# A change to a kernel

A Trainium2 kernel in raw Bass. Each change is traced through the code before it is run; then its result is given, and at the end why.

## The inputs

From the reference program:

~~~python
kernel_name = 'mk_hybrid_d1_jaxref_r8_3efc69'
~~~

The reference program's inputs, by name, type and shape:

~~~text
L0_attn_a_x: float32 [16, 256, 128]
L0_attn_a_Wq: float32 [128, 128]
L0_attn_a_bq: float32 [128]
L0_attn_a_Wk: float32 [128, 128]
L0_attn_a_bk: float32 [128]
L0_attn_a_Wv: float32 [128, 128]
L0_attn_a_bv: float32 [128]
L0_attn_a_Wo: float32 [128, 128]
L0_attn_a_bo: float32 [128]
L0_attn_a_nrope_freq: float32 [1]
L0_attn_b_attn_w: float32 [384, 128]
L0_attn_b_attn_b: float32 [384]
L0_attn_b_out_w: float32 [128, 128]
L0_attn_b_out_b: float32 [128]
L0_ffn_w1_w: float32 [512, 128]
L0_ffn_w1_s: float32 [512]
L0_ffn_w2_w: float32 [512, 128]
L0_ffn_w2_s: float32 [512]
L0_ffn_h1_w: float32 [512, 512]
L0_ffn_h1_s: float32 [512]
L0_ffn_h2_w: float32 [512, 512]
L0_ffn_h2_s: float32 [512]
L0_ffn_w3_w: float32 [128, 512]
L0_ffn_w3_s: float32 [128]
~~~

## The kernel

This version passes the check below. Parts that the changes do not touch are left out, as marked.

~~~python
from contextlib import ExitStack
import concourse.bass as bass
import numpy as np
from concourse import mybir
F32 = mybir.dt.float32
F32R = mybir.dt.float32r
BF16 = mybir.dt.bfloat16
I32 = mybir.dt.int32
ALU = mybir.AluOpType
ACT = mybir.ActivationFunctionType
AX = mybir.AxisListType
P = 128
B, T, E = 16, 256, 128
# ... lines 14 to 16 left out
BLOCKS = B * T // TOK
# ... lines 18 to 28 left out
GROUPS = 4
QUART = P // GROUPS
SCALE_B = DB**-0.5
MASKED = -1e30
# ... lines 33 to 50 left out
def is_block(b, t):
    return isinstance(b.t, int) and b.t == t
def build(nc, io):
    ctx = ExitStack()
    with ctx:
        scope = [ctx]
        def sb(name, shape, dt=F32):
            return scope[-1].enter_context(nc.sbuf_tensor(name, shape, dt))
        def sem(name):
            return ctx.enter_context(nc.semaphore(name))
        banks5 = ctx.enter_context(nc.psum_tensor("banks5", [P, 5, 512], F32))
# ... lines 62 to 95 left out
        def pool_constants(pool):
# ... lines 97 to 100 left out
            nc.gpsimd.affine_select(out=ident[:, :], in_=ident[:, :], compare_op=ALU.not_equal, fill=1.0,
                                    base=0, pattern=[[-1, P]], channel_multiplier=1).then_inc(s_const, 1)
        CONSTANTS = 4
        class Norm:
# ... lines 105 to 127 left out
                for s in range(TILES):
                    nc.vector.tensor_scalar(xn[:, s, :], X[:, bass.ds(TILES * t + s, 1), :], mv[:, s, 0:1],
                                            rstd[:, s:s + 1], ALU.subtract, ALU.mult).then_inc(self.xn, 1)
            def dve_shift(self, dve, b):
                dve.wait_ge(self.rstd, b.t + 1)
                dve.wait_ge(self.xn, TILES * b.t)
                nc.vector.scalar_tensor_tensor(out=shift[:, :], in0=mv[:, :, 0], scalar=-1.0, in1=rstd[:, :],
                                               op0=ALU.mult, op1=ALU.mult).then_inc(self.shift, 1)
            def act_apply(self, act, b):
                t = b.t
                act.wait_ge(self.shift, t - 1)
                act.wait_ge(self.read, t)
                for s in range(TILES):
                    nc.scalar.activation(xn[:, s, :], X[:, bass.ds(TILES * t + s, 1), :], ACT.Identity,
                                         bias=shift[:, s:s + 1], scale=rstd[:, s:s + 1]).then_inc(self.xn, 1)
            def pool(self, pool, b):
                t = b.t
                pool.wait_ge(self.moments, TILES * (t + 1))
                nc.gpsimd.tensor_tensor(veps[:, :], mv[:, :, 1], eps_t[:, :], ALU.add).then_inc(self.veps, 1)
                pool.wait_ge(self.veps, t + 1)
                pool.wait_ge(self.xn, TILES * t)
                nc.gpsimd.tensor_tensor(rstd[:, :], veps[:, :], mhalf[:, :], ALU.pow).then_inc(self.rstd, 1)
            def pe(self, pe, b, bank):
                pe.wait_ge(self.xn, TILES * (b.t + 1))
                for s in range(TILES):
                    last = nc.tensor.transpose(bank[:, s * P:(s + 1) * P], xn[:, s, :], ident[:, :])
                last.then_inc(self.read, 1)
            def dve_free(self, dve):
                dve.wait_ge(self.read, BLOCKS)
        def mm(out, lhsT, rhs, start=True, stop=True):
            return nc.tensor.matmul(out, lhsT, rhs, start=start, stop=stop)
        def project(bank, w, xT):
            return mm(bank[:, :], w, xT)
        def token_major(bank, xT, w):
            for s in range(TILES):
                last = mm(bank[:, s * P:(s + 1) * P], xT[:, s * P:(s + 1) * P], w)
            return last
        def tiles_of(bank):
            return bank[:, :].rearrange("p (s e) -> p s e", s=TILES)
        def wait(engine, semaphore, value):
            if not isinstance(value, int) or value > 0:
                engine.wait_ge(semaphore, value)
        LAST = BLOCKS - 1
        FIRST_BLOCK, SECOND_BLOCK = Block(0, 0), Block(0, 1)
        LAST_BLOCK = Block(BLOCKS // 2 - 1, 1)
        def run_inner(engine, body):
            last = BLOCKS // 2 - 1
            with engine.Fori(0, last - 1) as i:
                body(engine, Block(i, 1), True, True, True)
                body(engine, Block(i + 1, 0), True, True, True)
            body(engine, Block(last - 1, 1), True, True, True)
# ... lines 179 to 185 stand in the diff
        o_dram = nc.dram_tensor("b_o_dram", (GROUPS, P, TOK), F32)
        inv_dram = nc.dram_tensor("b_inv_dram", (HB, TOK), F32)
        s_wB = sem("b_weights_loaded")
        s_cp = sem("b_masks_ready")
        s_cr = sem("b_constant_rows_made")
        s_i = sem("b_constant_rows_stored")
        constant_rows = sb("b_constant_rows", [DB, 2, TOK])
# ... lines 193 to 206 stand in the diff
            for i in range(2):
                for which, dram in enumerate((q_dram, k_dram)):
                    sp.dma_start(dram[i].ap()[:, SLOTS - 1].rearrange("h d t -> d h t"),
                                 constant_rows[:, which:which + 1, :].to_broadcast([DB, HB, TOK])).then_inc(s_i, 16)
        def attention_a(link):
            wA = sb("wA", [P, 6, E])
            WQ, WQR, WK, WKR, WV, WO = range(6)
            C = sb("cosines", [P, T])
            S = sb("sines", [P, T])
            qT = [sb(f"a_qT{i}", [P, TOK]) for i in range(2)]
            kT = [sb(f"a_kT{i}", [P, TOK]) for i in range(2)]
            v = [sb(f"a_v{i}", [P, TILES, E]) for i in range(2)]
            turned = sb("a_turned", [P, TOK])
            straight = sb("a_straight", [P, TOK])
            prob = [sb(f"a_prob{i}", [P, HA, 2, T]) for i in range(SEQS)]
            probT = [sb(f"a_probT{i}", [P, 2, T]) for i in range(HA)]
            mx = [sb(f"a_mx{i}", [P, HA, 2]) for i in range(SEQS)]
            nm = [sb(f"a_nm{i}", [P, HA, 2]) for i in range(SEQS)]
            total = [sb(f"a_total{i}", [P, HA, 2]) for i in range(SEQS)]
            inv = [sb(f"a_inv{i}", [P, HA, 2]) for i in range(SEQS)]
            oT = sb("a_oT", [P, TOK])
            tab = [sb(f"a_tab{i}", [P, T]) for i in range(4)]
            tcol = sb("a_tcol", [P, 8])
            posi = sb("a_posi", [P, T], I32)
            misc = banks[0:2]
            y_bank = banks[2]
            score = banks5[:, 3:5, :]
            pT_bank = [banks3[:, 0, :], banks3[:, 1, :]]
            o_bank = banks3[:, 2, :]
            norm = Norm("a")
            s_w = sem("a_weights_loaded")
            s_tab = sem("a_table_steps_pool")
            s_tabd = sem("a_table_steps_dve")
            s_taba = sem("a_table_steps_act")
            s_tr = sem("a_rope_tables_ready")
            s_xT = sem("a_xnT_ready")
            s_q = sem("a_q_product")
            s_qr = sem("a_q_rotated_product")
            s_k = sem("a_k_product")
            s_kr = sem("a_k_rotated_product")
            s_v = sem("a_v_product")
            s_st = sem("a_rope_straight")
            s_tu = sem("a_rope_turned")
            s_ro = sem("a_rope_added")
            s_vr = sem("a_v_ready")
            s_sc = sem("a_scores")
            s_mx = sem("a_max")
            s_nm = sem("a_negative_max")
            s_ex = sem("a_exponentials")
            s_in_ = sem("a_inverse_total")
            s_no = [sem(f"a_probabilities_normalised{h}") for h in range(HA)]
            s_pt = [sem(f"a_probabilities_transposed{h}") for h in range(HA)]
            s_pc = [sem(f"a_probabilities_copied{h}") for h in range(HA)]
            s_pv = sem("a_values_weighted")
            s_oc = sem("a_outputs_copied")
            s_y = sem("a_projected")
            s_bo = sem("a_bias_added_to_x")
            s_done = sem("a_x_updated")
            def sp_program(sp):
                sp.dma_start(wA[:, :, :], io["wA"].rearrange("p (w e) -> p w e", e=E)).then_inc(s_w, 16)
                sp.dma_start(X[:, TILES:2 * TILES, :], x_dram[:, TILES:2 * TILES, :]).then_inc(s_x1, 16)
                sp.dma_start(rows[:, :, :], io["rows"].rearrange("p (r e) -> p r e", e=E)).then_inc(s_in, 16)
                for n in (FIRST_BLOCK, SECOND_BLOCK):
                    ffn["sp_piece"](sp, n, True)
                sp.dma_start(X[:, 2 * TILES:, :], x_dram[:, 2 * TILES:, :]).then_inc(s_x2, 16)
            UNITS = SEQS * HA
            def pool_tables(pool):
                nc.gpsimd.iota(posi[:, :], pattern=[[1, T]], base=0, channel_multiplier=0).then_inc(s_tab, 1)
                pool.wait_ge(s_cols, 16)
                pool.wait_ge(s_tabd, 3)
                nc.gpsimd.tensor_tensor(tcol[:, 3:4], tcol[:, 2:3], col("exponent"), ALU.pow).then_inc(s_tab, 1)
            def act_tables(act):
                act.wait_ge(s_cols, 16)
                nc.scalar.activation(tcol[:, 0:1], col("freq"), ACT.Exp, scale=-1.0).then_inc(s_taba, 1)
                act.wait_ge(s_tabd, 6)
                nc.scalar.activation(tab[1][:, :], tab[0][:, :], ACT.Sin).then_inc(s_taba, 1)
                nc.scalar.activation(tab[2][:, :], tab[3][:, :], ACT.Sin).then_inc(s_taba, 1)
            def dve_tables(dve):
                dve.wait_ge(s_taba, 1)
                nc.vector.tensor_scalar_add(tcol[:, 1:2], tcol[:, 0:1], 1.0).then_inc(s_tabd, 1)
                dve.wait_ge(s_tabd, 1)
                nc.vector.reciprocal(tcol[:, 4:5], tcol[:, 1:2]).then_inc(s_tabd, 1)
                dve.wait_ge(s_tabd, 2)
                nc.vector.tensor_scalar(tcol[:, 2:3], tcol[:, 4:5], SDT_L, MIN_L * BASE_FREQUENCY,
                                        ALU.mult, ALU.add).then_inc(s_tabd, 1)
            def dve_angles(dve):
                dve.wait_ge(s_tab, 2)
                nc.vector.tensor_copy(tab[1][:, :], posi[:, :]).then_inc(s_tabd, 1)
                dve.wait_ge(s_tabd, 4)
                nc.vector.tensor_scalar(tab[2][:, :], tab[1][:, :], tcol[:, 3:4], float(ANGLE_STEP / 2),
                                        ALU.mult, ALU.mult).then_inc(s_tabd, 1)
                dve.wait_ge(s_tabd, 5)
                nc.vector.tensor_scalar_min(tab[0][:, :], tab[2][:, :], BELOW_PI)
                nc.vector.tensor_scalar(tab[3][:, :], tab[2][:, :], -1.0, float(np.pi / 2),
                                        ALU.mult, ALU.add).then_inc(s_tabd, 1)
            def dve_products(dve):
                dve.wait_ge(s_taba, 3)
                dve.wait_ge(s_cols, 16)
                nc.vector.tensor_tensor(tab[0][:, :], tab[1][:, :], tab[2][:, :], ALU.mult).then_inc(s_tabd, 1)
                nc.vector.tensor_tensor(tab[3][:, :], tab[1][:, :], tab[1][:, :], ALU.mult).then_inc(s_tabd, 1)
                dve.wait_ge(s_tabd, 8)
                nc.vector.tensor_scalar(S[:, :], tab[0][:, :], col("sign"), 2.0, ALU.mult, ALU.mult).then_inc(s_tr, 1)
                nc.vector.tensor_scalar(tab[1][:, :], tab[3][:, :], col("spatial"), -2.0,
                                        ALU.mult, ALU.mult).then_inc(s_tabd, 1)
                dve.wait_ge(s_tabd, 9)
                nc.vector.tensor_scalar_add(C[:, :], tab[1][:, :], 1.0).then_inc(s_tr, 1)
            def pe_T(pe, n):
                pe.wait_ge(s_tu, 2 * n.t)
                norm.pe(pe, n, misc[0])
            def pe_proj(pe, n, which):
                t = n.t
                xT = xnT[n.odd][:, :]
                if which == "q":
                    pe.wait_ge(s_xT, t + 1)
                    pe.wait_ge(s_vr, t)
                    project(misc[1], wA[:, WQ, :], xT).then_inc(s_q, 1)
                elif which == "qr":
                    pe.wait_ge(s_xT, t + 1)
                    project(misc[0], wA[:, WQR, :], xT).then_inc(s_qr, 1)
                elif which == "k":
                    pe.wait_ge(s_st, 2 * t + 1)
                    project(misc[1], wA[:, WK, :], xT).then_inc(s_k, 1)
                elif which == "kr":
                    pe.wait_ge(s_tu, 2 * t + 1)
                    project(misc[0], wA[:, WKR, :], xT).then_inc(s_kr, 1)
                elif which == "v":
                    pe.wait_ge(s_st, 2 * t + 2)
                    token_major(misc[1], xT, wA[:, WV, :]).then_inc(s_v, 1)
            def pe_scores(pe, b, s):
# ... lines 336 to 338 left out
                for qt in range(2):
                    for h in range(HA):
                        at = slice(DA * h, DA * (h + 1))
                        last = mm(score[:, h, qt * T:(qt + 1) * T],
                                  qT[b.odd][at, s * T + qt * P:s * T + (qt + 1) * P],
                                  kT[b.odd][at, s * T:(s + 1) * T])
                last.then_inc(s_sc, 1)
            def pe_probT(pe, b, s, h):
                pe.wait_ge(s_no[h], SEQS * b.t + s + 1)
                wait(pe, s_pc[h], SEQS * b.t + s)
                for kc in range(2):
                    for qt in range(2):
                        last = nc.tensor.transpose(pT_bank[h][:, kc * T + qt * P:kc * T + (qt + 1) * P],
                                                   prob[s][:, h, qt, kc * P:(kc + 1) * P], ident[:, :])
                last.then_inc(s_pt[h], 1)
            def pe_pv(pe, b, s):
# ... lines 355 to 359 left out
                for kc in range(2):
                    for h in range(HA):
                        at = slice(DA * h, DA * (h + 1))
                        last = mm(o_bank[at, s * T:(s + 1) * T], v[b.odd][:, 2 * s + kc, at], probT[h][:, kc, :],
                                  start=kc == 0, stop=kc == 1)
                last.then_inc(s_pv, 1)
# ... lines 366 to 399 left out
            def pe_program(pe):
# ... lines 401 to 403 left out
                norm.pe(pe, b0, misc[0])
# ... lines 405 to 433 left out
            def act_xT(act, n):
                act.wait_ge(norm.read, n.t + 1)
                nc.scalar.activation(xnT[n.odd][:, :], misc[0][:, :], ACT.Copy).then_inc(s_xT, 1)
            def act_exp(act, b, s):
                act.wait_ge(s_nm, SEQS * b.t + s + 1)
                for h in range(HA):
                    wait(act, s_pt[h], SEQS * (b.t - 1) + s + 1)
                    for qt in range(2):
                        last = nc.scalar.activation(prob[s][:, h, qt, :], score[:, h, qt * T:(qt + 1) * T], ACT.Exp,
                                                    bias=nm[s][:, h, qt:qt + 1], scale=SCALE_A,
                                                    accum_out=total[s][:, h, qt:qt + 1])
                    last.then_inc(s_ex, 1)
# ... lines 446 to 450 left out
            def act_normalise(act, b, s):
                act.wait_ge(s_in_, SEQS * b.t + s + 1)
                act.wait_ge(s_ex, UNITS * b.t + HA * (s + 1))
                for qt in range(2):
                    last = nc.scalar.activation(prob[s][:, 1, qt, :], prob[s][:, 1, qt, :], ACT.Copy,
                                                scale=inv[s][:, 1, qt:qt + 1])
                last.then_inc(s_no[1], 1)
# ... lines 458 to 511 left out
            def dve_rope(dve, n, which):
                t = n.t
                k = which in ("k", "kr")
                if which in ("q", "k"):
                    dve.wait_ge(s_k if k else s_q, t + 1)
                    dve.wait_ge(s_ro, 2 * t + k)
                    nc.vector.scalar_tensor_tensor(
                        out=as_seqs(straight[:, :]), in0=as_seqs(misc[1][:, :]), scalar=col("bk" if k else "bq"),
                        in1=C[:, :].unsqueeze(1).to_broadcast([P, SEQS, T]), op0=ALU.add, op1=ALU.mult).then_inc(s_st, 1)
                else:
                    dve.wait_ge(s_kr if k else s_qr, t + 1)
                    nc.vector.scalar_tensor_tensor(
                        out=as_seqs(turned[:, :]), in0=as_seqs(misc[0][:, :]), scalar=col("bkr" if k else "bqr"),
                        in1=S[:, :].unsqueeze(1).to_broadcast([P, SEQS, T]), op0=ALU.add, op1=ALU.mult).then_inc(s_tu, 1)
            def dve_v(dve, n):
                dve.wait_ge(s_v, n.t + 1)
                nc.vector.tensor_tensor(v[n.odd][:, :, :], tiles_of(misc[1]), row4("bv"), ALU.add).then_inc(s_vr, 1)
# ... lines 529 to 538 left out
            def dve_normalise(dve, b, s):
                dve.wait_ge(s_in_, SEQS * b.t + s + 1)
                for qt in range(2):
                    last = nc.vector.tensor_scalar_mul(prob[s][:, 0, qt, :], prob[s][:, 0, qt, :],
                                                       inv[s][:, 0, qt:qt + 1])
                last.then_inc(s_no[0], 1)
# ... lines 545 to 591 left out
                norm.dve_stats(dve, b0)
                dve_angles(dve)
                norm.dve_apply(dve, b0, True)
                dve_products(dve)
                dve.wait_ge(s_x1, 16)
                norm.dve_stats(dve, b1)
                dve.wait_ge(s_tr, 2)
                dve_rope(dve, b0, "q")
                dve_rope(dve, b0, "qr")
                norm.dve_apply(dve, b1, False)
                dve_rope(dve, b0, "k")
                dve_rope(dve, b0, "kr")
                dve.wait_ge(s_in, 16)
                dve_v(dve, b0)
                ffn["dve_scales"](dve)
                dve.wait_ge(s_x2, 16)
                dve_max(dve, b0, 0)
                dve_negate(dve, b0, 0)
                dve_rope(dve, b1, "q")
                dve_rope(dve, b1, "qr")
                for n in (b0, b1):
                    ffn["beside"]["dve"](dve, n)
                dve_body(dve, b0, False, True, True)
                run_inner(dve, dve_body)
                nxt = link["next"]
                dve_inverse(dve, LAST_BLOCK, 0)
                dve_normalise(dve, LAST_BLOCK, 0)
                dve_max(dve, LAST_BLOCK, 1)
                dve_negate(dve, LAST_BLOCK, 1)
                nxt["norm"].dve_stats(dve, b1)
                dve_update(dve, LAST_BLOCK.after(-1))
                dve_inverse(dve, LAST_BLOCK, 1)
                dve_normalise(dve, LAST_BLOCK, 1)
                nxt["norm"].dve_apply(dve, b1, False)
                for c in range(KC):
                    nxt["dve_gate"](dve, b0, c)
                    if c == 0:
                        nxt["dve_xlo"](dve, b1)
            def dve_tail(dve, c):
                if c == 0:
                    dve_update(dve, LAST_BLOCK, o_bank)
            def pool_rope(pool, n, k):
                pool.wait_ge(s_st, 2 * n.t + k + 1)
                pool.wait_ge(s_tu, 2 * n.t + k + 1)
                nc.gpsimd.tensor_tensor((kT if k else qT)[n.odd][:, :], straight[:, :], turned[:, :],
                                        ALU.add).then_inc(s_ro, 1)
            def pool_body(pool, b, before, one, two):
                if two:
                    norm.pool(pool, b.after(2))
                else:
                    link["next"]["norm"].pool(pool, FIRST_BLOCK)
# ... lines 643 to 648 stand in the diff
                    pool_rope(pool, b.after(2), 0)
                if is_block(b, 0):
                    ffn["beside"]["pool"](pool, b.after(2))
            def pool_program(pool):
                b0, b1 = Block(0, 0), Block(0, 1)
                norm.pool(pool, b0)
                pool_b_constants(pool)
                norm.pool(pool, b1)
                pool_rope(pool, b0, 0)
                pool_rope(pool, b0, 1)
                for n in (b0, b1):
                    ffn["beside"]["pool"](pool, n)
                pool_rope(pool, b1, 0)
                pool.wait_ge(s_in, 16)
                pool_body(pool, b0, False, True, True)
                run_inner(pool, pool_body)
                nxt = link["next"]
                nc.gpsimd.tensor_tensor(xblk(LAST), xblk(LAST), row4("bo"), ALU.add).then_inc(s_bo, 1)
                nxt["norm"].pool(pool, b1)
                for c in range(KC):
                    nxt["pool_hlo"](pool, b0, c)
            return Stage(done=s_done, sp=sp_program, act_tables=act_tables, act=act_program, dve_tables=dve_tables,
                         dve=dve_program, dve_tail=dve_tail, pool_tables=pool_tables, pool=pool_program, pe=pe_program,
                         pe_last=pe_last, pe_tail=pe_tail, act_tail=lambda act, c: None, pool_tail=lambda pool, c: None)
        ffn = {}
        GENERAL = ((0, 0), (0, 1), (1, 0))
        WHOLE = ((0, 0), (0, 1))
        def ffn_weights():
            whi = sb("whi", [P, WCOLS], F32R)
            wlo = sb("wlo", [P, WCOLS], F32R)
            piece = 704
            stage = sb("w_stage", [P, 2, piece])
            s_w = [sem(f"f_weights_loaded{i}") for i in range(2)]
            s_hi = sem("f_weights_hi")
            s_lo = sem("f_weights_lo")
            sc = sb("f_scales", [P, 2, KC])
            s_sc = sem("f_scales_ready")
            n = WCOLS // piece
            some = sb("f_lo_in_piece", [P, WCOLS // piece])
            some_row = sb("f_lo_in_row", [P, 1])
            ones = sb("f_ones", [P, 1])
            flag = sb("f_lo_anywhere", [1, 1], I32)
            s_sm = sem("f_lo_counted")
            s_cnt = sem("f_lo_summed")
            s_all = sem("f_lo_total")
            s_flag = sem("f_lo_flag_ready")
            def sp_piece(sp, b, fresh):
                if not fresh:
                    sp.wait_ge(s_sm, b.t - 1)
                sp.dma_start(stage[:, b.odd, :], io["wF"][:, bass.ds(piece * b.t, piece)]).then_inc(s_w[b.odd], 16)
            def sp_split(sp):
# ... lines 700 to 727 left out
            def pe_total(pe):
                pe.wait_ge(s_cnt, 1)
                pe.wait_ge(s_sc, 3)
                mm(banks[1][0:1, 0:1], some_row[:, :], ones[:, :]).then_inc(s_all, 1)
# ... lines 732 to 738 left out
        def feed_forward(layer, link):
# ... lines 740 to 767 left out
            def product(out, w, x, kcs, sl, parts):
                terms = [(w[i][:, kc, sl], x[j][kc]) for kc in range(kcs) for i, j in parts]
                for n, (l, r) in enumerate(terms):
                    last = mm(out, l, r, start=n == 0, stop=n == len(terms) - 1)
                return last
            def pe_gate(pe, n, c, parts, pair=None):
# ... lines 774 to 783 left out
                sl = slice(c * P, (c + 1) * P)
                product(a_bank[slot][:, :], ffn["w1"], x, 1, sl, parts)
                product(b_bank[slot][:, :], ffn["w2"], x, 1, sl, parts).then_inc(s_ab, 1)
            def pe_hidden(pe, b, second, parts, beside=None):
# ... lines 788 to 791 left out
                for c in range(KC):
                    pe.wait_ge(s_ghi[c % 2], 4 * t + 2 * second + c // 2)
                    for kc in range(KC):
                        if c == 0:
                            pe.wait_ge(ready[kc % 2], (4 * t if second else 2 * t) + kc // 2 + 1)
                        for n, (i, j) in enumerate(parts):
                            last = mm(z_bank[c % 2], w[i][:, kc, c * P:(c + 1) * P], x[j][:, kc, :],
                                      start=kc == 0 and n == 0, stop=kc == KC - 1 and n == len(parts) - 1)
                    last.then_inc(s_z, 1)
                    if beside:
                        beside(c)
            def pe_down(pe, b, parts):
                t = b.t
                for kc in range(KC):
                    pe.wait_ge(s_glo[kc % 2], 4 * t + 2 + kc // 2 + 1)
                    for n, (i, j) in enumerate(parts):
                        last = mm(y_bank, ffn["w3"][i][:, kc, :], (g2hi, g2lo)[j][:, kc, :],
                                  start=kc == 0 and n == 0, stop=kc == KC - 1 and n == len(parts) - 1)
                last.then_inc(s_y, 1)
            def pe_yT(pe, b):
                pe.wait_ge(s_ys, b.t + 1)
                for s in range(TILES):
                    last = nc.tensor.transpose(y_bank[:, s * P:(s + 1) * P], yT[:, s * P:(s + 1) * P], ident[:, :])
                last.then_inc(s_yt, 1)
# ... lines 816 to 846 left out
            def pe_tail(pe, parts, at):
                if at == 0:
                    pe.wait_ge(s_done, LAST)
# ... lines 850 to 967 left out
            def pool_body(pool, b, before, one, two):
# ... lines 969 to 980 left out
                for c in range(KC):
                    if nxt or not is_block(b, LAST) or c < KC - 1:
# ... lines 983 to 995 left out
        def attention_b(link):
            WQ, WK, WV, WO = range(4)
            REP = 2 * DB
# ... lines 999 to 1002 left out
            seg = sb("b_segment_max", [P, GROUPS, SEQS, GROUPS, 3])
            mx = [sb(f"b_max{i}", [P, SEQS, 2, GROUPS, PAIRS]) for i in range(HALVES)]
            nmT = [sb(f"b_negative_max{i}", [2 * GROUPS, TOK], F32R) for i in range(HALVES)]
            o_sb = sb("b_o", [P, GROUPS, TOK])
# ... lines 1007 to 1012 left out
            misc = banks[0]
            first_pass = banks5[:, 1:5, :]
# ... lines 1015 to 1029 left out
            s_ml = [[sem(f"b_max_rows_loaded{half}_{i}") for i in range(2)] for half in range(HALVES)]
            s_p2 = sem("b_second_scores")
            s_ex = sem("b_exponentials")
            s_ms = sem("b_masked")
            s_turn = sem("b_mask_turn")
            s_pv = sem("b_values_weighted")
            s_pv0 = sem("b_values_weighted_first_pair")
            s_oc = sem("b_output_copied")
            s_os = sem("b_output_stored")
            s_inv = sem("b_inverse_denominator")
            s_ol = sem("b_output_loaded")
            s_is = sem("b_inverse_stored")
            s_il = sem("b_inverse_loaded")
            s_on = sem("b_output_normalised")
            s_y = sem("b_projected")
            s_bo = sem("b_bias_added_to_x")
            s_done = sem("b_x_updated")
            STEPS = SEQS * GROUPS
            UNITS = STEPS * PAIRS
            HALF = STEPS // HALVES
            MAX1_AT, T_AT, Q_AT, K_AT, V_AT, MAX0_AT, OUT_AT = 0, 1, 2, 3, 4, 5, 6
            INVERSE_AT = 2
            GATE_AT = {2: 0, 4: 1, 6: 2}
            HEAD_PAIR = 1
            LOADS = 16 * 2
            STORES = 16 * 6
            def group(n):
                return n // SEQS, n % SEQS
            def rows_of(j):
                return slice(QUART * j, QUART * (j + 1))
            def pe_T(pe, n):
                norm.pe(pe, n, misc)
            def pe_q(pe, n):
                pe.wait_ge(s_xT, n.t + 1)
                project(misc, wB[:, WQ, :], xnT[n.odd][:, :]).then_inc(s_q, 1)
            def pe_k(pe, n):
                pe.wait_ge(s_lo, 2 * n.t + 1)
                project(misc, wB[:, WK, :], xnT[n.odd][:, :]).then_inc(s_k, 1)
            def pe_v(pe, n):
                token_major(misc, xnT[n.odd], wB[:, WV, :]).then_inc(s_v, 1)
            def pe_out(pe, b, bank=misc):
                pe.wait_ge(s_on, b.t + 2)
                token_major(bank, oTn, wB[:, WO, :]).then_inc(s_y, 1)
            def pe_first(pe, m, n):
                g, s = group(n)
                if n % HALF == 0:
                    pe.wait_ge(s_ld[n // HALF][m.odd], LOADS * (m.pair + 1))
                at = s * T
                q, k = qs[m.odd], ks[m.odd]
                wait(pe, s_red, UNITS * m.t + PAIRS * n)
                for qt, into in ((1, slice(P, 3 * P)), (0, slice(0, P))):
# ... lines 1081 to 1089 stand in the diff
                for s in range(SEQS):
                    for qt in range(2):
                        tile = 2 * s + qt
                        last = nc.tensor.transpose(misc[0:2 * GROUPS, tile * P:(tile + 1) * P],
                                                   mx[half][:, s, qt, :, :], ident[:, :])
                last.then_inc(s_mt, 1)
            def second_banks(b, p):
                return second_spare if p and is_block(b, LAST) else second_pass
            def pe_second(pe, b, n, p):
                g, s = group(n)
                if is_block(b, LAST):
                    if (n, p) == (0, 1):
                        pe.wait_ge(s_red, UNITS * BLOCKS)
                    pe.wait_ge(s_ex, UNITS * b.t + max(PAIRS * n + p - 1, 0))
                else:
                    wait(pe, s_ex, UNITS * b.t + PAIRS * n + p)
                at = s * T
                heads = ((0, 2 * p), (1, 2 * p + 1))
                banks2 = second_banks(b, p)
                for i, j in heads:
                    out = banks2[:, i, 0:3 * P].rearrange("p (c q) -> p c q", c=3)
                    mm(out[:, 0:3:2, :], ks[b.odd][rows_of(j), g, at:at + P], qs[b.odd][rows_of(j), g, at:at + T])
                for i, j in heads:
                    last = mm(banks2[:, i, P:2 * P], ks[b.odd][rows_of(j), g, at + P:at + T],
                              qs[b.odd][rows_of(j), g, at + P:at + T])
                last.then_inc(s_p2, 1)
            def pe_values(pe, b, n):
                g, s = group(n)
                if is_block(b, LAST):
                    return pe_values_in_parts(pe, b, n)
                pe.wait_ge(s_ms, UNITS * b.t + PAIRS * (n + 1))
                if s == 0:
                    wait(pe, s_oc, GROUPS * b.t + g)
                if n == 0:
                    pe.wait_ge(s_vr, b.t + 1)
                for kc in range(2):
                    for j in range(GROUPS):
                        pr = prob[n % 2][:, j // 2, :, j % 2, :]
                        last = mm(o_bank[QUART * j:QUART * j + REP, s * T + kc * P:(s + 1) * T],
                                  va[b.odd][:, 2 * s + kc, g * GROUPS + j, :],
                                  pr[:, 1:2, :] if kc else pr[:, 0:3:2, :], start=kc == 0, stop=kc == 1)
                last.then_inc(s_pv, 1)
            def pe_values_in_parts(pe, b, n):
                g, s = group(n)
                if s == 0:
                    pe.wait_ge(s_oc, GROUPS * b.t + g)
                for p, done in ((0, s_pv0), (1, s_pv)):
                    pe.wait_ge(s_ms, UNITS * b.t + PAIRS * n + p + 1)
                    for kc in range(2):
                        for j in (2 * p, 2 * p + 1):
                            pr = prob[n % 2][:, p, :, j % 2, :]
                            last = mm(o_bank[QUART * j:QUART * j + REP, s * T + kc * P:(s + 1) * T],
                                      va[b.odd][:, 2 * s + kc, g * GROUPS + j, :],
                                      pr[:, 1:2, :] if kc else pr[:, 0:3:2, :], start=kc == 0, stop=kc == 1)
                    last.then_inc(done, 1)
            def pe_step(pe, b, n, before, one, two, parts=None):
                prev, nxt = link["prev"], link["next"]
                n1, n2 = b.after(1), b.after(2)
                if n % HALF == 0:
                    pe.wait_ge(s_ml[n // HALF][b.odd], 16 * (b.pair + 1))
                if is_block(b, 0) and n == 0:
                    for slot in range(2):
                        pe.wait_ge(prev["hi_written"][slot], 4 * BLOCKS)
                pe_second(pe, b, n, 0)
                if one:
                    pe_first(pe, n1, n)
                if is_block(b, 0) and n == 0:
                    prev["pe_tail"](pe, parts, 0)
                pe_second(pe, b, n, 1)
                if is_block(b, 0) and n == 1:
                    pe.wait_ge(prev["done"], BLOCKS)
                if not one and n > 2:
# ... lines 1162 to 1168 stand in the diff
                    pe_values(pe, b.after(-1), STEPS - 1)
                if n == MAX1_AT:
                    pe.wait_ge(s_nm, HALVES * b.t + 1)
                    pe_maxT(pe, b, 1)
                if is_block(b, 0) and n == 0:
                    prev["pe_tail"](pe, parts, 1)
                if two and n == T_AT:
                    pe.wait_ge(s_nm, HALVES * (b.t + 1))
                    pe_T(pe, n2)
                if two and n == Q_AT:
                    pe_q(pe, n2)
                if two and n == K_AT:
                    pe_k(pe, n2)
                if one and n == V_AT:
                    if two:
                        pe.wait_ge(s_lo, 2 * (b.t + 3))
                    else:
                        pe.wait_ge(s_nm, HALVES * (b.t + 1))
                    pe_v(pe, n1)
                if one and n == MAX0_AT:
                    pe.wait_ge(s_vr, b.t + 2)
                    pe_maxT(pe, n1, 0)
                if before and one and n == OUT_AT:
                    pe.wait_ge(s_nm, HALVES * (b.t + 1) + 1)
                    pe_out(pe, b.after(-1))
                if not one and n == T_AT:
                    pe.wait_ge(s_nm, HALVES * BLOCKS)
                    nxt["pe_T"](pe, FIRST_BLOCK)
                if not one and n in GATE_AT:
                    nxt["pe_gate"](pe, FIRST_BLOCK, GATE_AT[n], parts, HEAD_PAIR)
            def pe_body(pe, b, before, one, two, parts=None):
                for n in range(STEPS):
                    pe_step(pe, b, n, before, one, two, parts)
                if not one:
                    pe_values(pe, b, STEPS - 1)
            def pe_front(pe, b, at, c):
                if is_block(b, LAST - 1):
                    if at == "first" and c == 1:
                        pe.wait_ge(s_wB, 16)
                        pe.wait_ge(link["prev"]["split_written"], BLOCKS)
                        pe_T(pe, FIRST_BLOCK)
                    if at == "first" and c == 2:
                        pe_q(pe, FIRST_BLOCK)
                    if at == "first" and c == 3:
                        pe_k(pe, FIRST_BLOCK)
                    if at == "second" and c == 0:
                        pe.wait_ge(s_lo, 2)
                        pe_v(pe, FIRST_BLOCK)
                    if at == "second" and c == 2:
                        pe.wait_ge(s_vr, 1)
                        pe_T(pe, SECOND_BLOCK)
                    if at == "second" and c == 3:
                        pe_q(pe, SECOND_BLOCK)
                if is_block(b, LAST) and (at, c) == ("first", 0):
                    pe_k(pe, SECOND_BLOCK)
                if is_block(b, LAST):
                    if at == "first" and c == 0:
                        pe.wait_ge(s_cp, 4)
                        for slot in range(2):
                            pe.wait_ge(link["prev"]["gates_read"][slot], 2 * BLOCKS)
                    pe_first(pe, FIRST_BLOCK, c if at == "first" else HALF + c)
                    if at == "second" and c == 1:
                        pe.wait_ge(s_lo, 4)
                        pe_maxT(pe, FIRST_BLOCK, 0)
            def pe_begin(pe, parts):
                pe.wait_ge(s_c, 2)
                pe_body(pe, FIRST_BLOCK, False, True, True, parts)
            def pe_program(pe):
                run_inner(pe, pe_body)
            def pe_last(pe, parts):
                nxt = link["next"]
                pe_body(pe, LAST_BLOCK, True, False, False, parts)
                nxt["pe_gate"](pe, FIRST_BLOCK, KC - 1, parts, HEAD_PAIR)
                pe.wait_ge(nxt["split_written"], 1)
                pe_out(pe, LAST_BLOCK.after(-1))
                pe.wait_ge(s_done, LAST)
                nxt["pe_T"](pe, SECOND_BLOCK)
            def pe_tail(pe, at, c):
                if (at, c) == ("second", KC - 1):
                    pe.wait_ge(s_oc, GROUPS * BLOCKS)
                    pe_out(pe, LAST_BLOCK, o_bank)
            def act_xT(act, n):
                act.wait_ge(norm.read, n.t + 1)
                nc.scalar.activation(xnT[n.odd][:, :], misc[:, :], ACT.Copy).then_inc(s_xT, 1)
            def act_hi(act, n, k):
                act.wait_ge(s_k if k else s_q, n.t + 1)
                wait(act, s_st[1 - n.odd], STORES * (n.pair + n.odd))
                nc.scalar.activation(split["k_hi" if k else "q_hi"][:, :], misc[:, :], ACT.Identity,
                                     bias=col("bk_b" if k else "bq_b")).then_inc(s_hi, 1)
            def act_exp(act, b, n, p):
                act.wait_ge(s_p2, UNITS * b.t + PAIRS * n + p + 1)
                if is_block(b, LAST) and n > 1:
                    act.wait_ge(s_pv if p else s_pv0, n - 1 + (STEPS * b.t if p else 0))
                elif p == 0:
                    wait(act, s_pv, STEPS * b.t + n - 1)
                nc.scalar.activation(prob[n % 2][:, p, :, :, :],
                                     second_banks(b, p)[:, :, 0:3 * P].rearrange("p b (c q) -> p c b q", c=3), ACT.Exp,
                                     scale=SCALE_B).then_inc(s_ex, 1)
            def act_out(act, b, g):
                act.wait_ge(s_pv, STEPS * b.t + SEQS * (g + 1))
                if g == 0:
                    wait(act, s_os, 16 * b.t)
                nc.scalar.activation(o_sb[:, g, :], o_bank[:, :], ACT.Copy).then_inc(s_oc, 1)
            def act_max(act, m, half):
                act.wait_ge(s_mt, HALVES * m.t + half + 1)
                wait(act, s_ml[half][1 - m.odd], 16 * (m.pair + m.odd))
                nc.scalar.activation(nmT[half][:, :], misc[0:2 * GROUPS, :], ACT.Copy, scale=-1.0).then_inc(s_nm, 1)
            def act_max_rows(act, m, half):
                act.wait_ge(s_nm, HALVES * m.t + half + 1)
                act.wait_ge(s_p1, STEPS * m.t + HALF * (half + 1))
                act.dma_start(qs[m.odd][3 * DB::QUART, 2 * half:2 * half + 2, :].bitcast(F32), nmT[half][:, :].bitcast(F32))\
                    .then_inc(s_ml[half][m.odd], 16)
            def act_body(act, b, before, one, two):
                prev, nxt = link["prev"], link["next"]
                n1, n2 = b.after(1), b.after(2)
                for n in range(STEPS):
# ... lines 1285 to 1294 left out
                    if before and n == 0:
                        act_out(act, b.after(-1), GROUPS - 1)
# ... lines 1297 to 1306 left out
                    if not one and n == T_AT:
                        act.wait_ge(s_pv, STEPS * LAST)
# ... lines 1309 to 1311 left out
                if not one:
                    act_out(act, b, GROUPS - 1)
                    nxt["act_tanh"](act, FIRST_BLOCK, KC - 1, HEAD_PAIR)
                    nxt["act_xhi"](act, SECOND_BLOCK)
            def act_front(act, b, at, c):
                if is_block(b, LAST - 1):
# ... lines 1318 to 1322 left out
                if is_block(b, LAST) and (at, c) == ("first", 0):
                    act_hi(act, SECOND_BLOCK, 1)
                if is_block(b, LAST) and (at, c) == ("second", 2):
# ... lines 1326 to 1332 left out
            def dve_lo(dve, n, k):
                dve.wait_ge(s_hi, 2 * n.t + k + 1)
                hi, lo = (split[("k_" if k else "q_") + part] for part in ("hi", "lo"))
                nc.vector.scalar_tensor_tensor(out=lo[:, :], in0=misc[:, :], scalar=col("bk_b" if k else "bq_b"),
                                               in1=hi[:, :].bitcast(F32), op0=ALU.add,
                                               op1=ALU.subtract).then_inc(s_lo, 1)
            def dve_v(dve, n):
                dve.wait_ge(s_v, n.t + 1)
                nc.vector.tensor_tensor(
                    va[n.odd][:, :, :, 0:DB], misc[:, :].rearrange("p (s h d) -> p s h d", s=TILES, h=HB),
                    row4("bv_b").rearrange("p s (h d) -> p s h d", h=HB), ALU.add).then_inc(s_vr, 1)
            def dve_first(dve, m, n):
                g, s = group(n)
                dve.wait_ge(s_p1, STEPS * m.t + n + 1)
                for p in range(PAIRS):
                    nc.vector.reduce_max(seg[:, g, s, 2 * p:2 * p + 2, :],
                                         first_pass[:, 2 * p:2 * p + 2, 0:3 * P].rearrange("p b (c k) -> p b c k", c=3),
# ... lines 1350 to 1361 left out
            def dve_down(dve, b, bank=misc):
# ... lines 1363 to 1407 left out
            def dve_front(dve, b, at, c):
                if is_block(b, LAST - 2) and at == "between":
                    norm.dve_stats(dve, FIRST_BLOCK)
                if is_block(b, LAST - 2) and at == "second":
# ... lines 1412 to 1414 left out
                if is_block(b, LAST - 1) and at == "first" and c == 3:
                    dve_lo(dve, FIRST_BLOCK, 0)
                    norm.dve_stats(dve, SECOND_BLOCK)
                if is_block(b, LAST - 1) and at == "between":
                    dve_lo(dve, FIRST_BLOCK, 1)
                if is_block(b, LAST - 1) and at == "second":
# ... lines 1421 to 1424 left out
                if is_block(b, LAST) and (at, c) == ("first", 0):
                    dve_lo(dve, SECOND_BLOCK, 1)
                if is_block(b, LAST) and at == "first":
# ... lines 1428 to 1430 left out
                if is_block(b, LAST) and at == "second":
# ... lines 1432 to 1442 left out
            def pool_mask(pool, b, n, p):
# ... lines 1444 to 1446 left out
                nc.gpsimd.affine_select(out=pr, in_=pr, compare_op=ALU.is_ge, fill=0.0, base=0,
                                        pattern=[[0, 4], [1, P]], channel_multiplier=-1).then_inc(s_ms, 1)
# ... lines 1449 to 1474 left out
            def pool_front(pool, b, at, c):
                if is_block(b, LAST - 2) and (at, c) == ("second", 1):
                    norm.pool(pool, FIRST_BLOCK)
                if is_block(b, LAST - 1) and (at, c) == ("first", KC - 1):
# ... lines 1479 to 1489 left out
            def value(sp, v):
                return v if isinstance(v, int) else sp.snap(v)
# ... lines 1492 to 1495 left out
            def sp_rows(sp, n, v, fresh):
# ... lines 1497 to 1505 left out
                if fresh:
                    sp.wait_ge(link["prev"]["products"], 2 * KC * (LAST - 1 + n.odd) + KC)
                for half in range(HALVES):
# ... lines 1509 to 1511 left out
                    heads = slice(g * GROUPS, (g + 2) * GROUPS)
# ... lines 1513 to 1516 left out
            def out_values(sp, b):
                return {"copied": value(sp, GROUPS * (b.t + 1)), "stored": value(sp, 16 * (b.t + 1)),
                        "read": value(sp, b.t + 1)}
            def sp_out(sp, b, v):
                sp.wait_ge(s_oc, v["copied"])
                if is_block(b, LAST):
                    sp.wait_ge(s_ol, 32 * LAST)
# ... lines 1524 to 1526 left out
                view = o_dram.ap().rearrange("g (j r) t -> (g j) r t", r=QUART)
# ... lines 1528 to 1578 left out
        for at, link in enumerate(links):
# ... lines 1580 to 1582 left out
        def sp_store(sp):
            for t in range(BLOCKS):
                sp.wait_ge(done, t + 1)
                at = slice(TILES * t, TILES * (t + 1))
# ... lines 1587 to 1676 left out
~~~

## The check

Each version is built for the chip and then run in the instruction-level simulator with its race detector on. The run must end, and the outputs must be finite and agree with the reference within bounds. A version can fail by a data race, a semaphore race, a deadlock, NaN or inf, wrong values, a read of memory that it has not written, or a refusal by the build. The simulator fills memory that was never written with NaN and refuses most reads of bytes that still belong to an earlier tile.

## Change 1, to the kernel above

~~~diff
--- before.py
+++ after.py
@@ -179,7 +179,7 @@
             body(engine, Block(last, 0), True, True, False)
         wB = sb("wB", [P, 4, E])
         ident_b = sb("b_ident", [P, P], BF16)
-        mask = sb("b_mask", [P, GROUPS, P], BF16)
+        mask = sb("b_mask", [P, 2 * GROUPS - 1, 2, P], BF16)
         SLOTS = QUART // DB
         q_dram = [nc.dram_tensor(f"b_q_dram{i}", (HB, SLOTS, DB, TOK), F32) for i in range(2)]
         k_dram = [nc.dram_tensor(f"b_k_dram{i}", (HB, SLOTS, DB, TOK), F32) for i in range(2)]
@@ -193,14 +193,18 @@
         def pool_b_constants(pool):
             nc.gpsimd.memset(constant_rows[:, :, :], 0.0).then_inc(s_cr, 1)
             nc.gpsimd.memset(ident_b[:, :], 0.0).then_inc(s_cp, 1)
-            nc.gpsimd.memset(mask[:, :, :], 0.0).then_inc(s_cp, 1)
             pool.wait_ge(s_cr, 1)
             nc.gpsimd.memset(constant_rows[0:1, 1, :], 1.0).then_inc(s_cr, 1)
-            pool.wait_ge(s_cp, 2)
+            pool.wait_ge(s_cp, 1)
             nc.gpsimd.affine_select(out=ident_b[:, :], in_=ident_b[:, :], compare_op=ALU.not_equal, fill=1.0,
                                     base=0, pattern=[[-1, P]], channel_multiplier=1).then_inc(s_cp, 1)
-            nc.gpsimd.affine_select(out=mask[:, 0:3:2, :], in_=mask[:, 0:3:2, :], compare_op=ALU.is_ge, fill=MASKED,
-                                    base=0, pattern=[[0, 2], [-1, P]], channel_multiplier=1).then_inc(s_cp, 1)
+        def pool_mask_zero(pool):
+            nc.gpsimd.memset(mask[:, :, :, :], 0.0).then_inc(s_cp, 1)
+        def pool_mask_rows(pool):
+            pool.wait_ge(s_cp, 3)
+            nc.gpsimd.affine_select(out=mask[:, :, :, :], in_=mask[:, :, :, :], compare_op=ALU.is_ge, fill=MASKED,
+                                    base=-QUART * (GROUPS - 1), pattern=[[QUART, 2 * GROUPS - 1], [0, 2], [-1, P]],
+                                    channel_multiplier=1).then_inc(s_cp, 1)
         def sp_b_constants(sp):
             sp.dma_start(wB[:, :, :], io["wB"].rearrange("p (w e) -> p w e", e=E)).then_inc(s_wB, 16)
             sp.wait_ge(s_cr, 2)
@@ -643,6 +647,10 @@
                 nc.gpsimd.tensor_tensor(xblk(b.t), xblk(b.t), row4("bo"), ALU.add).then_inc(s_bo, 1)
                 if one:
                     pool_rope(pool, b.after(1), 1)
+                if is_block(b, LAST - 2):
+                    pool_mask_zero(pool)
+                if is_block(b, LAST - 1):
+                    pool_mask_rows(pool)
                 if two and not is_block(b, 0):
                     ffn["beside"]["pool"](pool, b.after(2))
                 if two:
@@ -1081,9 +1089,11 @@
                     for j in range(GROUPS):
                         mm(first_pass[:, j, into], q[rows_of(j), g, at + qt * P:at + (qt + 1) * P],
                            k[rows_of(j), g, at:at + (qt + 1) * P], start=qt == 1, stop=False)
-                for j in range(GROUPS):
-                    out = first_pass[:, j, 0:3 * P].rearrange("p (c k) -> p c k", c=3)
-                    last = mm(out[:, 0:3:2, :], ident_b[:, :], mask[:, 0:3:2, :], start=False, stop=True)
+                for i in range(GROUPS):
+                    for j in range(GROUPS):
+                        out = first_pass[rows_of(i), j, 0:3 * P].rearrange("p (c k) -> p c k", c=3)
+                        last = mm(out[:, 0:3:2, :], ident_b[rows_of(j), rows_of(j)],
+                                  mask[rows_of(j), GROUPS - 1 + i - j, :, :], start=False, stop=True)
                 last.then_inc(s_p1, 1)
             def pe_maxT(pe, m, half):
                 pe.wait_ge(s_mx, 2 * (HALVES * m.t + half + 1))
@@ -1162,7 +1172,7 @@
                     if n == 3:
                         pe.wait_ge(nxt["split_written"], 1)
                     for _ in range(2):
-                        mm(misc[:, :], ident_b[:, :], mask[:, :, :].rearrange("p g k -> p (g k)"))
+                        mm(misc[:, :], ident_b[:, :], mask[:, 0:2, :, :].rearrange("p g c k -> p (g c k)"))
                 if n:
                     pe_values(pe, b, n - 1)
                 elif before:
~~~

### Trace

1. The diff, hunk by hunk.
 - Hunk 1: `mask` grows from `[P, GROUPS, P]` to `[P, 2 * GROUPS - 1, 2, P]`, bf16. That is 4·128·2 = 1024 bytes per partition before and 7·2·128·2 = 3584 after.
 - Hunk 2: `pool_b_constants` loses the mask memset and mask `affine_select`. Its wait on `s_cp` goes from 2 to 1. `pool_mask_zero` and `pool_mask_rows` hold the removed work, with a new pattern and base.
 - Hunk 3: attention A's `pool_body` calls them at blocks `LAST - 2` and `LAST - 1`.
 - Hunk 4: `pe_first` replaces 4 full-array mask matmuls by 16 matmuls of 32×32 tiles into `first_pass` (banks 1 to 4 of `banks5`).
 - Hunk 5: the filler matmul into `misc` reads `mask[:, 0:2, :, :]`.

2. Space. Growth is 2560 bytes per partition. The constants and several allocations are left out, so no total can be formed. This remains a small residual risk.

3. Do the new helpers run, and exactly once? With `WIDE` bank tiles of 512 columns and `tiles_of` splitting a bank into TILES of 128, TOK is 512, so BLOCKS = 16·256/512 = 8, LAST = 7, and `last` in `run_inner` is 3. The stream is: `pool_body(pool, b0, ...)` with t = 0; the loop `Fori(0, last - 1)` with i = 0, 1, giving t = 1, 2, 3, 4 as runtime values; then `Block(2, 1)`, t = 5; then `Block(last, 0)`, t = 6. `is_block` demands `isinstance(b.t, int)`, so the loop bodies emit neither helper. t = 5 = LAST - 2 emits `pool_mask_zero`, and t = 6 = LAST - 1 emits `pool_mask_rows`. Both are static blocks, each emitted once, and neither call sits under `if two`, which is False at t = 6. "WIDE" is no name in the code; the width comes from `[P, 5, 512]`.

4. Count of `s_cp`. Ident memset: 1. `pool.wait_ge(s_cp, 1)`. Ident select: 2. Mask memset at t = 5: 3. `pool.wait_ge(s_cp, 3)`. Mask select: 4. Could the wait for 1 be met by some other increment? At that point only the ident memset has been issued, so no. Could the wait for 3 pass without the mask memset? Only three increments exist before it, and all are needed, whatever their completion order. The reader's `pe.wait_ge(s_cp, 4)` needs all four. No printed wait uses an intermediate value of the old order: `sp_b_constants` waits for `s_cr`, whose two increments are unchanged.

5. Was the removed wait for 2 covering something else? It ordered the mask memset before the mask select, and that job is now held by the wait for 3. The ident select needs only the ident memset. The constant rows have `pool.wait_ge(s_cr, 1)` of their own. The Trainium skill on GPSIMD warns that consecutive Pool instructions are no barrier between cores; here each dependent pair has a semaphore between it, so this closes.

6. Who reads `mask` and `ident_b`, and when first? `pe_first` is first called in `pe_front` under `is_block(b, LAST)`, after `pe.wait_ge(s_cp, 4)` at `("first", 0)`. That is in the feed-forward stage's last block. The Pool reaches t = 6 of attention A before its own feed-forward work, so the fourth increment depends on nothing the PE does after that wait. Pool's new wait depends only on Pool's earlier instructions. No cycle. Every later `pe_first` and the filler follow on the same PE queue, so they also see a finished mask.

7. Values of the mask. `base=-QUART * (GROUPS - 1)` = -96, pattern `[[32, 7], [0, 2], [-1, 128]]`, multiplier 1. Element (p, d, c, k) stays 0 where p + 32·(d - 3) - k ≥ 0 and becomes -1e30 elsewhere. The shape [128, 7, 2, 128] matches the three pattern dims. All 1792 elements per partition were zeroed by the memset, so nothing unwritten is read.

8. What does a tile matmul add? lhsT is `ident_b[rows_of(j), rows_of(j)]`, the diagonal 32×32 block, which is an identity. rhs is `mask[rows_of(j), 3 + i - j, :, :]`. Output row 32i + r receives element p = 32j + r, d = 3 + i - j, kept zero where 32j + r + 32(i - j) - k ≥ 0, that is 32i + r ≥ k. The old full matmul gave row q the condition q ≥ k for the two slots 0 and 2. Identical.
 Spot checks: i = 0, j = 3 gives d = 0; row 0 has p = 96, 96 - 96 - k ≥ 0 only at k = 0. i = 3, j = 0 gives d = 6; row 96 has p = 0, 96 - k ≥ 0 up to k = 96. i = j = 1 gives d = 3; row 32 keeps k ≤ 32. The index spans 0 to 6, inside 7.

9. Operand legality. lhsT [32, 32] and rhs [32, 2, 128] start at the same partition 32j; the output `first_pass[rows_of(i), j, ...]` starts at 32i, [32, 2, 128], 256 fp32 columns inside one bank. The skill's TensorE page allows starts at 0/32/64/96 for row and column tiles. Both operands are bf16.

10. Accumulation bits. The score matmul with qt = 1 has `start=True`, writes columns 128 to 383 of bank j on all 128 partitions and clears the bits of that bank in all four quadrants. qt = 0 has start False, so it overwrites columns 0 to 127 and sets their bits. The mask tiles write columns 0-127 and 256-383 with start False. Those bits are set in every quadrant by the full-height scores, so each tile adds. Each (i, j) covers its quadrant once, so nothing is masked twice. `stop=True` has no hardware effect according to the PSUM page.

11. Can two row tiles meet in one bank? The PSUM page warns that TensorE writes from different row tiles into one bank × quadrant collide. Row tile j is fixed by `rows_of(j)` of the operands, and the bank is `first_pass[:, j]`. The scores before it also use `q[rows_of(j)]` into bank j. For every i, row tile j therefore writes only bank j. With i and j exchanged, four row tiles would share a bank; as written they do not. Different column tiles in one bank are disjoint partitions. This closes favourably.

12. Does one increment cover 16 matmuls? `last` is i = 3, j = 3. The TensorE page states that matmuls complete in program order even when tiles run concurrently, so `s_p1` reports all. Its count stays one per step, matching `dve.wait_ge(s_p1, STEPS * m.t + n + 1)`.

13. Filler: `mask[:, 0:2, :, :]` flattened is 2·2·128 = 512 columns, equal to `misc[:, :]`. Values are 0 or -1e30 times 0 or 1, hence finite, with default start True. It writes the same region at the same place as before, so no ordering changes.

14. Weighing. The riskiest new access is the tiled write into `first_pass[rows_of(i), j, ...]`; it closes on bank j being paired with row tile j. The late mask construction closes on `pe.wait_ge(s_cp, 4)`. What remains is the unseen SBUF total with 2560 more bytes, and the builder's acceptance of a three-dim select pattern. The forecast is a pass.

Verdict before the run: it passes the check (chance of passing: 88 in 100).

### Result

The version passed the check. It also gave the right result on a Trainium2 chip.

## Why change 1 passed

A near version failed with a data race:

~~~text
RaceCondition: Serialization hazard (Pool instruction with Q7 core 2 reading SBUF partitions 32-47 then Pool instruction with Q7 core 0 reading SBUF partitions 32-47): the earlier instruction is Pool instruction #59 and engine Pool is only synchronized with Pool instructions through #57 when the current instruction issues; two Q7 cores both reading, or both writing, the same 16 SBUF partitions at the same time can corrupt data and hang the Pool engine (seen on trn2 hardware). Make the Pool engine wait for the earlier instruction's completion before it issues the current one.
Earlier instruction:
[cut]
~~~

From that version to this one (the hunks that bear on the fault; 2 others are left out):

~~~diff
--- before.py
+++ after.py
@@ -180,5 +180,5 @@
         wB = sb("wB", [P, 4, E])
         ident_b = sb("b_ident", [P, P], BF16)
-        mask = sb("b_mask", [P, GROUPS, 2, P], BF16)
+        mask = sb("b_mask", [P, 2 * GROUPS - 1, 2, P], BF16)
         SLOTS = QUART // DB
         q_dram = [nc.dram_tensor(f"b_q_dram{i}", (HB, SLOTS, DB, TOK), F32) for i in range(2)]
@@ -194,14 +194,15 @@
             nc.gpsimd.memset(constant_rows[:, :, :], 0.0).then_inc(s_cr, 1)
             nc.gpsimd.memset(ident_b[:, :], 0.0).then_inc(s_cp, 1)
-            nc.gpsimd.memset(mask[:, :, :, :], 0.0).then_inc(s_cp, 1)
             pool.wait_ge(s_cr, 1)
             nc.gpsimd.memset(constant_rows[0:1, 1, :], 1.0).then_inc(s_cr, 1)
-            pool.wait_ge(s_cp, 2)
+            pool.wait_ge(s_cp, 1)
             nc.gpsimd.affine_select(out=ident_b[:, :], in_=ident_b[:, :], compare_op=ALU.not_equal, fill=1.0,
                                     base=0, pattern=[[-1, P]], channel_multiplier=1).then_inc(s_cp, 1)
-        def pool_mask_rows(pool, j):
-            at = slice(QUART * j, QUART * (j + 1))
-            nc.gpsimd.affine_select(out=mask[at, :, :, :], in_=mask[at, :, :, :], compare_op=ALU.is_ge, fill=MASKED,
-                                    base=0, pattern=[[QUART, GROUPS], [0, 2], [-1, P]],
+        def pool_mask_zero(pool):
+            nc.gpsimd.memset(mask[:, :, :, :], 0.0).then_inc(s_cp, 1)
+        def pool_mask_rows(pool):
+            pool.wait_ge(s_cp, 3)
+            nc.gpsimd.affine_select(out=mask[:, :, :, :], in_=mask[:, :, :, :], compare_op=ALU.is_ge, fill=MASKED,
+                                    base=-QUART * (GROUPS - 1), pattern=[[QUART, 2 * GROUPS - 1], [0, 2], [-1, P]],
                                     channel_multiplier=1).then_inc(s_cp, 1)
         def sp_b_constants(sp):
@@ -274,5 +275,4 @@
                 sp.dma_start(X[:, 2 * TILES:, :], x_dram[:, 2 * TILES:, :]).then_inc(s_x2, 16)
             UNITS = SEQS * HA
-            MASK_ROWS_IN = {LAST - 2: (0, 1), LAST - 1: (2, 3)}
             def pool_tables(pool):
                 nc.gpsimd.iota(posi[:, :], pattern=[[1, T]], base=0, channel_multiplier=0).then_inc(s_tab, 1)
@@ -648,6 +648,8 @@
                 if one:
                     pool_rope(pool, b.after(1), 1)
-                for j in MASK_ROWS_IN.get(b.t if isinstance(b.t, int) else -1, ()):
-                    pool_mask_rows(pool, j)
+                if is_block(b, LAST - 2):
+                    pool_mask_zero(pool)
+                if is_block(b, LAST - 1):
+                    pool_mask_rows(pool)
                 if two and not is_block(b, 0):
                     ffn["beside"]["pool"](pool, b.after(2))
~~~

The most fragile place is the build of `mask` on Pool between attention A's ordinary full-height work. Both `pool_mask_zero` and `pool_mask_rows` take `mask[:, :, :, :]`, start partition 0, so core k serves partitions 16k to 16k+15, as in the neighbouring `tensor_tensor` calls. Seven shifts with `base=-QUART * (GROUPS - 1)` make one full-height select enough. `pool.wait_ge(s_cp, 3)` orders the select after the memset.

The near version used `mask[at, :, :, :]` with `at = slice(QUART * j, QUART * (j + 1))`. For j = 1 the operand starts at 32, so core 0 reads partitions 32-47. A full-height instruction gives those partitions to core 2. The message names exactly that: core 2 in #59, then core 0, with Pool synchronized only through #57. The later instruction is likely the j = 1 select and #59 likely the preceding `pool_rope`; the text naming them is cut. No wait stood between them.

The deciding rule, two cores both reading, or both writing, the same 16 partitions without a completion wait, comes from the message; it is real on trn2. The PE side holds because row tile j writes only bank j, with `pe.wait_ge(s_cp, 4)` before the first read.

The trace in hindsight. The forecast was right. Steps 4, 5, 8 and 11 carried it: the semaphore counts, the select's dependence, the mask values and one row tile per bank. They never asked which Q7 core serves which partitions, the risk the near run exposed; step 5 considered only dependent pairs. Step 3 is false in "With `WIDE` bank tiles": the 512 comes from `[P, 5, 512]`, as that step itself later says. The other recounted numbers hold: 2560 bytes, t = 5 and 6, 1792 elements, 16 matmuls. TOK = 512 was inferred, its line being left out, and the total in step 2 rested on left-out allocations. The result settles the doubts about space and the three-dim pattern.

To carry over. When a Pool instruction is added or sliced to a partition range, compare its start partition with those of the unfinished Pool instructions before it; a different start can have two Q7 cores both reading, or both writing, the same 16 partitions unless a completion wait or an explicit drain stands between them.
